# A change to a kernel

A Trainium2 kernel in Tile for eight cores. Each change is traced through the code before it is run; then its result is given, and at the end why.

## The inputs

From the reference program:

~~~python
kernel_name = 'mk_adaln_d2_jaxref_r8_f7acf5'
~~~

The reference program's inputs, by name, type and shape, before any split over the cores:

~~~text
L0_attn_x: bfloat16 [2, 1024, 256]
L0_attn_Wq: bfloat16 [256, 256]
L0_attn_bq: bfloat16 [256]
L0_attn_Wk: bfloat16 [256, 256]
L0_attn_bk: bfloat16 [256]
L0_attn_Wv: bfloat16 [256, 256]
L0_attn_bv: bfloat16 [256]
L0_ffn_gate_w: bfloat16 [64, 256]
L0_ffn_gu_w: bfloat16 [64, 128, 256]
L0_ffn_dp_w: bfloat16 [64, 256, 64]
L0_ffn_sh_gate_w: bfloat16 [64, 256]
L0_ffn_sh_up_w: bfloat16 [64, 256]
L0_ffn_sh_down_w: bfloat16 [256, 64]
L0_ffn_sh_gate1_w: bfloat16 [1, 256]
L0_c: bfloat16 [2, 256]
L0_wmod: bfloat16 [256, 1536]
L1_attn_W_query: bfloat16 [256, 256]
L1_attn_W_key: bfloat16 [256, 256]
L1_attn_W_value: bfloat16 [256, 256]
L1_attn_W_out: bfloat16 [256, 256]
L1_attn_b_out: bfloat16 [256]
L1_ffn_W_q: bfloat16 [256, 128]
L1_ffn_keys: bfloat16 [2, 64, 64]
L1_ffn_down_embed: bfloat16 [512, 256]
L1_ffn_up_embed: bfloat16 [512, 256]
L1_ffn_gate_w: bfloat16 [256, 1024]
L1_ffn_up_w: bfloat16 [256, 1024]
L1_ffn_down_w: bfloat16 [1024, 256]
L1_c: bfloat16 [2, 256]
L1_wmod: bfloat16 [256, 1536]
~~~

## The kernel

This version passes the check below. Parts that the changes do not touch are left out, as marked.

~~~python
import numpy as np
import ml_dtypes
from concourse import mybir
import concourse.bass as bass
F32 = mybir.dt.float32
BF = mybir.dt.bfloat16
FH = mybir.dt.float16
AF = mybir.ActivationFunctionType
ALU = mybir.AluOpType
AX = mybir.AxisListType
ALL = ("core_a", "core_b", "hbm")
GROUPS = [list(range(8))]
def input_shard_spec():
    return {
        "L0_attn_x": (None, ALL, None),
        "L0_ffn_gu_w": (ALL, None, None),
        "L0_ffn_dp_w": (ALL, None, None),
    }
def _token_of_slot():
    m = np.arange(128)
    return 2 * (m % 64) + m // 64
def kernel(tc, ins, outs):
    nc = tc.nc
    out = outs[0]
# ... lines 25 to 46 stand in the diff
        nc.scalar.dma_start(out=xo[64:128], in_=xv[1])
        rows = sb.tile([8, 256], BF, name="rows")
        V.memset(rows[:], 0.0)
        identh = sb.tile([128, 128], FH, name="identh")
# ... lines 51 to 106 stand in the diff
        G.memset(mw[:, 0:896], 0.0)
        G.memset(mw[:, 1024:1920], -1e30)
        V.tensor_copy(mw[:, 896:1024], dneg)
        mask0 = sb.tile([128, 1024], BF, name="mask0")
        V.tensor_copy(mask0[:], mw[:, bass.ds((7 - pid) * 128, 1024)])
        ones1 = sb.tile([1, 128], BF, name="ones1")
        V.memset(ones1[:], 1.0)
# ... lines 114 to 117 left out
        colsp = small(BF)
        for t in range(2):
            PE.transpose(colsp[:, 8 * t:8 * t + 8], rows[0:8, 128 * t:128 * t + 128], ident[0:8, 0:8])
        cols = sb.tile([128, 2, 8], F32, name="cols")
        V.tensor_copy(cols[:].rearrange("p t c -> p (t c)"), colsp[:, 0:16])
        ct = sb.tile([128, 2, 4], F32, name="ct")
        S.activation(ct[:], cols[:, :, 0:4], AF.Tanh, scale=0.5)
        sc = sb.tile([128, 2, 4], F32, name="sc")
        V.scalar_tensor_tensor(out=sc[:], in0=ct[:], scalar=1.0, in1=cols[:, :, 0:4], op0=ALU.add, op1=ALU.mult)
        sch = sb.tile([128, 2, 4], FH, name="sch")
        V.tensor_scalar(out=sch[:], in0=sc[:], scalar1=0.5, scalar2=None, op0=ALU.mult)
        scb = sb.tile([128, 2, 4, 128], FH, name="scb")
        V.tensor_copy(scb[:], sch[:].unsqueeze(3).to_broadcast([128, 2, 4, 128]))
# ... lines 131 to 137 stand in the diff
                for kt in range(2):
                    PE.matmul(p[:, 2 * blk:2 * blk + 2], wmod[L][:, kt, 128 * blk:128 * blk + 128],
# ... lines 140 to 161 stand in the diff
                V.scalar_tensor_tensor(out=t[:, gi].rearrange("p b f -> p (b f)"), in0=s[:], scalar=-1.0, in1=a[:],
                                       op0=ALU.add, op1=ALU.mult)
        def layernorm(x_ap, name):
            st = wk.tile([128, 6], F32, name="lnst")
            V.bn_stats(out=st[:], in_=x_ap)
            mv = wk.tile([128, 2], F32, name="lnmv")
            V.bn_aggr(out=mv[:], in_=st[:])
            ve = wk.tile([128, 1], F32, name="lnve")
            V.tensor_scalar(out=ve[:], in0=mv[:, 1:2], scalar1=1e-5, scalar2=None, op0=ALU.add)
            rs = wk.tile([128, 1], F32, name="lnrs")
            G.tensor_tensor(out=rs[:], in0=ve[:], in1=mhalf[:, 0:1], op=ALU.pow)
            n = wk.tile([128, 256], FH, name="lnn")
            V.tensor_scalar(out=n[:], in0=x_ap, scalar1=mv[:, 0:1], scalar2=rs[:], op0=ALU.subtract, op1=ALU.mult)
            return n
        def normT(n, L, which, b, name, natural=False):
            p = small(FH)
            for kt in range(2):
                PE.transpose(p[:, 128 * kt:128 * kt + 128], n[:, 128 * kt:128 * kt + 128], identh[:])
            hT = wk.tile([128, 2, 128], FH, name=name)
            so, co = (0, 2) if which == 0 else (6, 8)
            for kt in range(2):
                o = hT[:, kt, :]
                i = p[:, 128 * kt:128 * kt + 128]
                if natural:
                    o = o.rearrange("p (u t) -> p t u", t=2)
                    i = i.rearrange("p (t u) -> p t u", t=2)
                if kt == 0:
                    S.activation(o, i, AF.Identity, bias=modc[L][:, so + kt, b:b + 1], scale=modc[L][:, co + kt, b:b + 1])
                else:
                    V.tensor_scalar(out=o, in0=i, scalar1=modc[L][:, co + kt, b:b + 1],
                                    scalar2=modc[L][:, so + kt, b:b + 1], op0=ALU.mult, op1=ALU.add)
            return hT
        def bcast(dst, src, stream, **kw):
            with tc.collective(replica_groups=GROUPS, shared_outs=[dst], sems=1, stream=stream) as cc:
# ... lines 196 to 263 stand in the diff
        shT = sb.tile([128, 2, 128], BF, name="shT")
        shdT = sb.tile([64, 256], BF, name="shdT")
        Mk = sb.tile([128, 2, 2, 128], FH, name="Mk")
        deT = sb.tile([128, 2, 512], BF, name="deT")
        def prep_router():
            p = small(BF, 1024)
            for kt in range(2):
                PE.transpose(p[:, 64 * kt:64 * kt + 64], gwn[:, 128 * kt:128 * kt + 128], ident[0:64, 0:64])
            V.tensor_copy(gwT[:].rearrange("p a b -> p (a b)"), p[:, 0:128])
        def prep_experts():
            i = 0
            for kt in range(2):
                for q in range(2):
                    p = small(BF, 1024)
# ... lines 278 to 290 left out
            for t in range(2):
# ... lines 292 to 296 left out
                else:
                    S.copy(dT[:, :, :, t], p[:, 0:512].rearrange("p (j q) -> p j q", j=4))
            p = small(BF, 1024)
            for kt in range(2):
                PE.transpose(p[:, 128 * kt:128 * kt + 128], shn[:, 128 * kt:128 * kt + 128], ident)
                PE.transpose(p[0:64, 256 + 128 * kt:384 + 128 * kt], shdn[:, kt, :], ident)
# ... lines 303 to 305 left out
        def prep_l1():
            G.memset(wqk[:], 0.0)
            for kt in range(2):
                for i in range(2):
                    G.tensor_copy(wqk[:, kt, :, i, :, 0:16], wqkv[:, kt, i, :].rearrange("p (s h d) -> p s h d", s=8, h=2))
# ... lines 311 to 317 stand in the diff
                for t in range(2):
                    for h in range(2):
                        c0 = 128 * kt + 64 * t
                        PE.matmul(ph[h][:, c0:c0 + 64], wqT[64 * h:64 * h + 64, 128 * kt:128 * kt + 128],
                                  keys[64 * h:64 * h + 64, t, :], start=True, stop=True)
            for h in range(2):
                S.copy(Mk[:].rearrange("p a b c -> p (a b) c")[:, :, 64 * h:64 * h + 64], ph[h][:, 0:256].rearrange("p (a c) -> p a c", c=64))
            for kt in range(2):
                p = small(BF, 1024)
                for q in range(4):
                    PE.transpose(p[:, 128 * q:128 * q + 128], den[:, q, 128 * kt:128 * kt + 128], ident)
                S.copy(deT[:, kt, :], p[:, 0:512])
        Wb = [sb.tile([128, 4, 1024], FH, name=f"Wb{b}") for b in range(2)]
        shp = [sb.tile([64, 128], FH, name=f"shp{b}") for b in range(2)]
        hT2s = []
        def stage_b(b):
            n = layernorm(x1[b][:], "n2")
            hT = normT(n, 0, 1, b, "hTb")
            hT2s.append(hT)
            bcast(HT[b][:], hT[:].rearrange("p a c -> p (a c)"), f"s{b}", repeat="R p f -> S p R f")
            p = small()
            for kt in range(2):
                PE.matmul(p[:, 0:64], hT[:, kt, :], gwT[:, kt, :], start=(kt == 0), stop=(kt == 1))
            lg = wk.tile([128, 64], F32, name="lg")
            V.tensor_copy(lg[:], p[:, 0:64])
            m8 = wk.tile([128, 8], F32, name="m8")
            V.max(out=m8[:], in_=lg[:])
            nm = wk.tile([128, 1], F32, name="nmb")
            V.tensor_scalar(out=nm[:], in0=m8[:, 0:1], scalar1=-1.0, scalar2=None, op0=ALU.mult)
            e = wk.tile([128, 64], F32, name="eb")
            S.activation(e[:], lg[:], AF.Exp, bias=nm[:])
            w = wk.tile([128, 64], F32, name="wb_")
            ws = wk.tile([128, 1], F32, name="wsb")
            V.scalar_tensor_tensor(out=w[:], in0=lg[:], scalar=m8[:, 7:8], in1=e[:], op0=ALU.is_ge, op1=ALU.mult, accum_out=ws[:])
            rw = wk.tile([128, 1], F32, name="rwb")
            V.reciprocal(out=rw[:], in_=ws[:])
            wh = wk.tile([128, 64], FH, name="whb")
            V.tensor_scalar(out=wh[:], in0=w[:], scalar1=rw[:], scalar2=None, op0=ALU.mult)
            pw = small(FH)
            PE.transpose(pw[0:64, 0:128], wh[:], identh[:])
            wT = wk.tile([64, 128], FH, name="wTb")
            V.tensor_copy(wT[:], pw[0:64, 0:128])
            wdst = wd[b][:, :].rearrange("e (r f) -> e r f", r=8)
            bcast(wdst, wT[:], f"s{b}", rearrange="R (S e) f -> S e R f")
            wsrc = wd[b][:, :].rearrange("(j e) f -> e j f", e=2)
            for e2 in range(2):
                nc.sync.dma_start(out=Wb[b][64 * e2:64 * e2 + 64], in_=wsrc[e2].partition_broadcast(64))
            p = small()
            for i in range(3):
                for kt in range(2):
                    lhs = g1b[:, kt, :] if i == 2 else shT[:, kt, 64 * i:64 * i + 64]
                    PE.matmul(p[0:64, 128 * i:128 * i + 128], lhs, hT[:, kt, :], start=(kt == 0), stop=(kt == 1))
# ... lines 370 to 382 stand in the diff
                for j in range(4):
                    gu = big()
                    for g in range(2):
# ... lines 386 to 396 stand in the diff
                        for j in range(4):
                            PE.matmul(dp[:, 256 * r2:256 * r2 + 256], inter[:, j, 128 * (rr + r2):128 * (rr + r2) + 128],
                                      dT[:, j].rearrange("p q t -> p (q t)"), start=(j == 0), stop=(j == 3))
                    r = 4 * c + rr
                    S.copy(part[b][:, r:r + 2, :].rearrange("p a b -> p (a b)"), dp[:])
            bcast(RB[b][:], part[b][:], f"s{b}", rearrange="R p S f -> S p R f")
        def stage_c2(b):
            p = small()
            PE.matmul(p[:, 0:256], shp[b][:], shdT[:], start=True, stop=False)
            for r in range(8):
                PE.matmul(p[:, 0:256], identh[:], RB[b][:, r, :], start=False, stop=(r == 7))
            t = wk.tile([128, 256], F32, name="t2", tag="tf")
            V.tensor_tensor(out=t[:], in0=p[:, 0:256], in1=modg[0][:, 1, b, :], op=ALU.mult)
            V.tensor_tensor(out=x2[b][:], in0=t[:], in1=x1[b][:], op=ALU.add)
        Qd = [sb.tile([64, 8, 128], FH, name=f"Qd{b}") for b in range(2)]
        Kd = [sb.tile([64, 8, 128], FH, name=f"Kd{b}") for b in range(2)]
        Vd = [sb.tile([128, 8, 34], FH, name=f"Vd{b}") for b in range(2)]
        vsrc = [sb.tile([128, 8, 2, 17], FH, name=f"vsrc{b}") for b in range(2)]
        for b in range(2):
            G.memset(vsrc[b][:], 1.0)
        Cd = [sb.tile([128, 8, 32], FH, name=f"Cd{b}") for b in range(2)]
        x3 = [sb.tile([128, 256], F32, name=f"x3{b}") for b in range(2)]
        def stage_d1(b):
            n = layernorm(x2[b][:], "n3")
            hT = normT(n, 1, 0, b, "hTd")
            qk = wk.tile([128, 8, 128], FH, name="qkd", tag="p16", bufs=6)
            p = big()
# ... lines 424 to 431 stand in the diff
            V.tensor_copy(vsrc[b][:, :, :, 0:16], pv[:, 0:256].rearrange("p (s h d) -> p s h d", s=8, h=2))
# ... lines 433 to 457 stand in the diff
            ctx = wk.tile([128, 8, 2, 16], FH, name="ctxd")
            V.tensor_tensor(out=ctx[:], in0=cv[:, :, :, 0:16], in1=rc[:].unsqueeze(3).to_broadcast([128, 8, 2, 16]), op=ALU.mult)
            bcast(Cd[b][:], ctx[:].rearrange("p q h d -> p q (h d)"), f"s{b}", rearrange="R p S f -> S p R f")
        def stage_d3(b):
            p = small(FH)
# ... lines 463 to 474 stand in the diff
        H4 = [HT[b][:].rearrange("p a c -> p (a c)").rearrange("p (k c) -> p k c", k=2) for b in range(2)]
        hT4s = []
        ysum = []
        def stage_e1(b):
            n = layernorm(x3[b][:], "n4")
            hT = normT(n, 1, 1, b, f"hTe{b}", natural=True)
            hT4s.append(hT)
            bcast(H4[b], hT[:], f"s{b}", repeat="R p k c -> S p k (R c)")
        def hperm(ap):
            return ap
        mid = [sb.tile([128, 8, 128], FH, name=f"mid{b}") for b in range(2)]
        sA = [sb.tile([128, 512], F32, name=f"sA{b}") for b in range(2)]
        def slots(hT, kt):
            return hT[:, kt, :].rearrange("p (u t) -> p t u", t=2)
# ... lines 489 to 508 stand in the diff
            for t in range(2):
                hsel = wk.tile([128, 2, 64], FH, name="hsel")
                V.tensor_copy(hsel[:], H4[t][:, :, bass.ds(512 * b + 64 * pid, 64)])
# ... lines 512 to 520 left out
            nm = wk.tile([128, 2], F32, name="nme")
            for t in range(2):
                V.max(out=t8[:, t, :], in_=rr[:, t, :])
            V.tensor_scalar(out=nm[:], in0=t8[:, :, 0], scalar1=-1.0, scalar2=None, op0=ALU.mult)
            for t in range(2):
                S.activation(ex[:, t, :], rr[:, t, :], AF.Exp, bias=nm[:, t:t + 1])
                S.activation(e8[:, t, :], t8[:, t, :], AF.Exp, bias=nm[:, t:t + 1])
            cmb = wk.tile([128, 8, 8], F32, name="cmbe")
            V.tensor_tensor(out=cmb[:], in0=e8[:, 0, :].unsqueeze(2).to_broadcast([128, 8, 8]),
                            in1=e8[:, 1, :].unsqueeze(1).to_broadcast([128, 8, 8]), op=ALU.mult)
            top = wk.tile([128, 8], F32, name="tope")
            V.max(out=top[:], in_=cmb[:].rearrange("p a b -> p (a b)"))
# ... lines 533 to 544 stand in the diff
            V.tensor_tensor(out=dz[:], in0=Z[:], in1=sw[:], op=ALU.subtract)
            V.tensor_tensor(out=W[:, 511:512], in0=W[:, 511:512], in1=dz[:], op=ALU.add)
            a = wk.tile([128, 512], FH, name="ae", tag="slc", bufs=3)
            V.scalar_tensor_tensor(out=a[:], in0=W[:], scalar=rz[:], in1=sA[b][:], op0=ALU.mult, op1=ALU.mult)
            pt = small(FH)
            for q in range(4):
                PE.transpose(pt[:, 128 * q:128 * q + 128], a[:, 128 * q:128 * q + 128], identh[:])
            aT = wk.tile([128, 4, 128], FH, name="aTe")
            S.copy(aT[:].rearrange("p a b -> p (a b)"), pt[:])
            y = small()
            for blk in range(8):
                PE.matmul(y[:, 0:256], mid[b][:, blk, :], dw1[:, blk, :], start=(blk == 0), stop=False)
            for q in range(4):
                PE.matmul(y[:, 0:256], aT[:, q, :], ue[:, q, :], start=False, stop=(q == 3))
            t = wk.tile([128, 256], F32, name="t4", tag="tf")
# ... lines 560 to 579 stand in the diff
        stage_c(0)
        stage_c2(0)
        stage_c(1)
# ... lines 583 to 595 left out
~~~

## The check

Each version is built for the chip and then run in the instruction-level simulator with its race detector on. The run must end, and the outputs must be finite and agree with the reference within bounds. A version can fail by a data race, a semaphore race, a deadlock, NaN or inf, wrong values, a read of memory that it has not written, or a refusal by the build. The simulator fills memory that was never written with NaN and refuses most reads of bytes that still belong to an earlier tile. Tile gives a tile its slot at its first write; tiles of one tag take their slots in the order in which the code first writes them, while other ready work may be reordered; a deadlock over slots is found when the kernel is built.

## Change 1, to the kernel above

~~~diff
--- before.py
+++ after.py
@@ -25,22 +25,39 @@
     V, S, G, PE = nc.vector, nc.scalar, nc.gpsimd, nc.tensor
     tok = _token_of_slot()
     diag_neg = np.where(tok[None, :] > tok[:, None], -1e30, 0.0).astype(ml_dtypes.bfloat16)
-    keep01 = (tok[None, :] >= tok[:, None]).astype(ml_dtypes.bfloat16)
+    diag_negT = np.ascontiguousarray(diag_neg.T)
     ident_np = np.eye(128).astype(ml_dtypes.bfloat16)
-    consts = np.concatenate([ident_np, diag_neg, keep01], axis=1)
+    consts = np.concatenate([ident_np, diag_neg, diag_negT], axis=1)
     consts_d = nc.inline_tensor(consts, name="consts_tab")
     identh_d = nc.inline_tensor(np.eye(128).astype(np.float16), name="identh_tab")
+    aug_np = np.zeros((128, 1), np.float32)
+    aug_np[[80, 112], 0] = 1.0
+    augb_d = nc.inline_tensor(aug_np, name="aug_tab")
     wd = [nc.dram_tensor(f"wd{b}", [8, 1024], FH) for b in range(2)]
     with (
         tc.sbuf_pool(name="sb", bufs=1) as sb,
         tc.sbuf_pool(name="wk", bufs=2) as wk,
         tc.psum_pool(name="psb", bufs=2) as psb,
         tc.psum_pool(name="pss", bufs=4) as pss,
+        tc.manual_schedule(engines={mybir.EngineType.SP}),
     ):
         def big(dt=F32, n=1024):
             return psb.tile([128, n], dt, name="big", tag="big")
         def small(dt=F32, n=512):
             return pss.tile([128, n], dt, name="small", tag="small")
+        warm = sb.tile([128, 2], F32, name="warm")
+        V.memset(warm[:], 0.0)
+        S.activation(warm[:], warm[:], AF.Exp)
+        junk = sb.tile([1, 64], FH, name="junk")
+        ngate = [0]
+        def gate(ap):
+            i = ngate[0]
+            ngate[0] += 1
+            nc.sync.dma_start(out=junk[0:1, i:i + 1], in_=ap)
+        def kt_load(name, ap, ncols):
+            t = sb.tile([128, 2, ncols], BF, name=name)
+            nc.sync.dma_start(out=t[:], in_=ap.rearrange("(t p) c -> p t c", p=128))
+            return t
         xo = sb.tile([128, 2, 256], BF, name="xo")
         xv = ins["L0_attn_x"].rearrange("b (p t) f -> t p b f", t=2)
         nc.sync.dma_start(out=xo[0:64], in_=xv[0])
@@ -51,56 +68,56 @@
         nc.scalar.dma_start(out=identh[:], in_=identh_d[:])
         cst = sb.tile([128, 384], BF, name="cst")
         nc.sync.dma_start(out=cst[:], in_=consts_d[:])
-        ident, dneg, keep = cst[:, 0:128], cst[:, 128:256], cst[:, 256:384]
-        nc.sync.dma_start(out=rows[0:2, :], in_=ins["L0_c"][:, :])
-        nc.sync.dma_start(out=rows[2:4, :], in_=ins["L1_c"][:, :])
+        ident, dneg, dnegT = cst[:, 0:128], cst[:, 128:256], cst[:, 256:384]
+        nc.scalar.dma_start(out=rows[0:2, :], in_=ins["L0_c"][:, :])
+        nc.scalar.dma_start(out=rows[2:4, :], in_=ins["L1_c"][:, :])
         nc.scalar.dma_start(out=rows[4:5, :], in_=ins["L0_attn_bq"].rearrange("(o f) -> o f", o=1))
-        nc.scalar.dma_start(out=rows[5:6, :], in_=ins["L0_attn_bk"].rearrange("(o f) -> o f", o=1))
         nc.scalar.dma_start(out=rows[6:7, :], in_=ins["L0_ffn_sh_gate1_w"][:, :])
         bvrow = sb.tile([1, 512], BF, name="bvrow")
-        nc.scalar.dma_start(out=bvrow[:, 0:256], in_=ins["L0_attn_bv"].rearrange("(o f) -> o f", o=1))
-        nc.scalar.dma_start(out=bvrow[:, 256:512], in_=ins["L1_attn_b_out"].rearrange("(o f) -> o f", o=1))
-        def kload(name, ap, ncols, eng):
-            t = sb.tile([128, 2, ncols], BF, name=name)
-            eng.dma_start(out=t[:], in_=ap.rearrange("(t p) c -> p t c", p=128))
-            return t
-        wmod = []
         w0 = sb.tile([128, 2, 1536], BF, name="wmod0")
         wm0v = ins["L0_wmod"].rearrange("(t p) c -> p t c", p=128)
         nc.sync.dma_start(out=w0[:, :, 0:512], in_=wm0v[:, :, 0:512])
-        wq = kload("wq", ins["L0_attn_Wq"], 256, nc.sync)
-        wkk = kload("wkk", ins["L0_attn_Wk"], 256, nc.scalar)
-        wv = kload("wv", ins["L0_attn_Wv"], 256, nc.scalar)
-        nc.sync.dma_start(out=w0[:, :, 512:1536], in_=wm0v[:, :, 512:1536])
+        wq = kt_load("wq", ins["L0_attn_Wq"], 256)
+        wkk = kt_load("wkk", ins["L0_attn_Wk"], 256)
+        nc.sync.dma_start(out=bvrow[:, 0:256], in_=ins["L0_attn_bv"].rearrange("(o f) -> o f", o=1))
+        nc.sync.dma_start(out=bvrow[:, 256:512], in_=ins["L1_attn_b_out"].rearrange("(o f) -> o f", o=1))
+        wv = kt_load("wv", ins["L0_attn_Wv"], 256)
+        nc.sync.dma_start(out=w0[:, :, 512:768], in_=wm0v[:, :, 512:768])
         gwn = sb.tile([64, 256], BF, name="gwn")
         nc.sync.dma_start(out=gwn[:], in_=ins["L0_ffn_gate_w"][:, :])
         gun = sb.tile([128, 8, 256], BF, name="gun")
-        nc.sync.dma_start(out=gun[:], in_=ins["L0_ffn_gu_w"].rearrange("e g h -> g e h"))
         dpn = sb.tile([128, 8, 2, 64], BF, name="dpn")
-        nc.sync.dma_start(out=dpn[:], in_=ins["L0_ffn_dp_w"].rearrange("e (p t) i -> p e t i", t=2))
         shn = sb.tile([128, 256], BF, name="shn")
-        nc.sync.dma_start(out=shn[0:64, :], in_=ins["L0_ffn_sh_gate_w"][:, :])
-        nc.sync.dma_start(out=shn[64:128, :], in_=ins["L0_ffn_sh_up_w"][:, :])
         shdn = sb.tile([128, 2, 64], BF, name="shdn")
-        nc.sync.dma_start(out=shdn[:], in_=ins["L0_ffn_sh_down_w"].rearrange("(t p) i -> p t i", p=128))
-        w1 = kload("wmod1", ins["L1_wmod"], 1536, nc.sync)
+        def loads_2():
+            nc.sync.dma_start(out=w0[:, :, 768:1536], in_=wm0v[:, :, 768:1536])
+            nc.sync.dma_start(out=shn[0:64, :], in_=ins["L0_ffn_sh_gate_w"][:, :])
+            nc.sync.dma_start(out=shn[64:128, :], in_=ins["L0_ffn_sh_up_w"][:, :])
+            nc.sync.dma_start(out=shdn[:], in_=ins["L0_ffn_sh_down_w"].rearrange("(t p) i -> p t i", p=128))
+        def loads_3():
+            nc.sync.dma_start(out=gun[:], in_=ins["L0_ffn_gu_w"].rearrange("e g h -> g e h"))
+            nc.sync.dma_start(out=dpn[:], in_=ins["L0_ffn_dp_w"].rearrange("e (p t) i -> p e t i", t=2))
+        w1 = sb.tile([128, 2, 1536], BF, name="wmod1")
         wmod = [w0, w1]
         wqkv = sb.tile([128, 2, 3, 256], BF, name="wqkv")
-        for i, nm in enumerate(("query", "key", "value")):
-            nc.sync.dma_start(out=wqkv[:, :, i, :], in_=ins["L1_attn_W_" + nm].rearrange("(t p) c -> p t c", p=128))
-        wo = kload("wo", ins["L1_attn_W_out"], 256, nc.sync)
-        wqn = kload("wqn", ins["L1_ffn_W_q"], 128, nc.sync)
         keys = sb.tile([128, 2, 64], BF, name="keys")
-        for h in range(2):
-            nc.sync.dma_start(out=keys[64 * h:64 * h + 64], in_=ins["L1_ffn_keys"].rearrange("t d k -> d t k"))
         den = sb.tile([128, 4, 256], BF, name="den")
-        nc.sync.dma_start(out=den[:], in_=ins["L1_ffn_down_embed"].rearrange("(t p) h -> p t h", p=128))
-        gw1 = kload("gw1", ins["L1_ffn_gate_w"], 1024, nc.sync)
-        uw1 = kload("uw1", ins["L1_ffn_up_w"], 1024, nc.sync)
         dw1 = sb.tile([128, 8, 256], BF, name="dw1")
-        nc.sync.dma_start(out=dw1[:], in_=ins["L1_ffn_down_w"].rearrange("(t p) h -> p t h", p=128))
         ue = sb.tile([128, 4, 256], BF, name="ue")
-        nc.sync.dma_start(out=ue[:], in_=ins["L1_ffn_up_embed"].rearrange("(t p) h -> p t h", p=128))
+        late = {}
+        def loads_4():
+            for i, nm in enumerate(("query", "key", "value")):
+                nc.sync.dma_start(out=wqkv[:, :, i, :], in_=ins["L1_attn_W_" + nm].rearrange("(t p) c -> p t c", p=128))
+            nc.sync.dma_start(out=w1[:], in_=ins["L1_wmod"].rearrange("(t p) c -> p t c", p=128))
+            late["wo"] = kt_load("wo", ins["L1_attn_W_out"], 256)
+            late["wqn"] = kt_load("wqn", ins["L1_ffn_W_q"], 128)
+            for h in range(2):
+                nc.sync.dma_start(out=keys[64 * h:64 * h + 64], in_=ins["L1_ffn_keys"].rearrange("t d k -> d t k"))
+            nc.sync.dma_start(out=den[:], in_=ins["L1_ffn_down_embed"].rearrange("(t p) h -> p t h", p=128))
+            late["gw1"] = kt_load("gw1", ins["L1_ffn_gate_w"], 1024)
+            late["uw1"] = kt_load("uw1", ins["L1_ffn_up_w"], 1024)
+            nc.sync.dma_start(out=dw1[:], in_=ins["L1_ffn_down_w"].rearrange("(t p) h -> p t h", p=128))
+            nc.sync.dma_start(out=ue[:], in_=ins["L1_ffn_up_embed"].rearrange("(t p) h -> p t h", p=128))
         pid = V.partition_id()
         HT = [sb.tile([128, 8, 256], FH, name=f"HT{b}") for b in range(2)]
         mw = HT[1][:].rearrange("p a c -> p (a c)").bitcast(BF)[:, 0:1920]
@@ -131,7 +148,7 @@
         g1b = sb.tile([128, 2, 64], BF, name="g1b")
         V.tensor_copy(g1b[:], cols[:, :, 6:7].to_broadcast([128, 2, 64]))
         modc = [None, None]
-        modg = [None, None]
+        modg = [sb.tile([128, 2, 2, 256], F32, name=f"modg{L}") for L in range(2)]
         def mod_cols(L, lo, hi, t):
             p = small()
             for blk in range(lo, hi):
@@ -140,22 +157,21 @@
                               sch[:, kt, 2 * L:2 * L + 2], start=(kt == 0), stop=(kt == 1))
             V.tensor_copy(t[:, lo:hi, :].rearrange("p a b -> p (a b)"), p[:, 2 * lo:2 * hi])
             V.tensor_scalar(out=t[:, lo + 2:lo + 4, :], in0=t[:, lo + 2:lo + 4, :], scalar1=1.0, scalar2=None, op0=ALU.add)
-        def mod_prep(L):
-            t = sb.tile([128, 12, 2], F32, name=f"modc{L}")
-            modc[L] = t
-            mod_cols(L, 0, 4, t)
-            mod_cols(L, 6, 10, t)
-        def mod_gates(L):
-            t = sb.tile([128, 2, 2, 256], F32, name=f"modg{L}")
-            modg[L] = t
-            for gi in range(2):
+        def mod_prep(L, parts=((0, 4), (6, 10))):
+            if modc[L] is None:
+                modc[L] = sb.tile([128, 12, 2], F32, name=f"modc{L}")
+            for lo, hi in parts:
+                mod_cols(L, lo, hi, modc[L])
+        def mod_gates(L, which=(0, 1)):
+            t = modg[L]
+            for gi in which:
                 p = small()
                 for b in range(2):
                     for kt in range(2):
                         PE.matmul(p[:, 256 * b:256 * b + 256], scb[:, kt, 2 * L + b, :],
                                   wmod[L][:, kt, 512 + 768 * gi:768 + 768 * gi], start=(kt == 0), stop=(kt == 1))
-                a = wk.tile([128, 512], F32, name="mga", tag="f512", bufs=4)
-                s = wk.tile([128, 512], F32, name="mgs", tag="f512", bufs=4)
+                a = wk.tile([128, 512], F32, name="mga", tag="f512", bufs=3)
+                s = wk.tile([128, 512], F32, name="mgs", tag="f512", bufs=3)
                 S.activation(a[:], p[:], AF.Abs)
                 V.tensor_scalar(out=s[:], in0=p[:], scalar1=0.0, scalar2=2.0, op0=ALU.is_ge, op1=ALU.mult)
                 V.tensor_scalar(out=a[:], in0=a[:], scalar1=0.25, scalar2=None, op0=ALU.max)
@@ -196,68 +212,99 @@
                 (r,) = cc.sems
                 inc = cc.remote_dma_broadcast_einops(dst, src, remote_sem=r, **kw)
                 cc.wait_inc(r, inc, acquire=[dst])
-        KTs = [sb.tile([128, 8, 256], FH, name=f"KT{b}") for b in range(2)]
-        Vs = [sb.tile([128, 8, 256], FH, name=f"Va{b}") for b in range(2)]
+        NN = [sb.tile([128, 8, 256], FH, name=f"NN{b}") for b in range(2)]
+        NT = [sb.tile([128, 8, 256], FH, name=f"NT{b}") for b in range(2)]
         x1 = [sb.tile([128, 256], F32, name=f"x1{b}") for b in range(2)]
-        mod_prep(0)
+        xg = [sb.tile([128, 256], F32, name=f"xg{b}") for b in range(2)]
+        wkT = sb.tile([128, 2, 256], BF, name="wkT")
         QTs = []
+        hTa = []
         def stage_a1(b):
             n = layernorm(xo[:, b, :], f"n{b}")
-            hT = normT(n, 0, 0, b, "hTa")
-            kT = wk.tile([128, 2, 128], FH, name="kTa")
-            p = small()
-            for m in range(2):
-                for kt in range(2):
-                    PE.matmul(p[:, 128 * m:128 * m + 128], wkk[:, kt, 128 * m:128 * m + 128], hT[:, kt, :],
-                              start=(kt == 0), stop=(kt == 1))
-            for m in range(2):
-                S.activation(kT[:, m, :], p[:, 128 * m:128 * m + 128], AF.Identity, bias=cols[:, m, 5:6])
-            bcast(KTs[b][:], kT[:].rearrange("p a c -> p (a c)"), f"s{b}", repeat="R p f -> S p R f")
-            p = small()
-            PE.matmul(p[:, 0:256], ones1[:], bvrow[:, 0:256], start=True, stop=False)
-            for kt in range(2):
-                PE.matmul(p[:, 0:256], hT[:, kt, :], wv[:, kt, :], start=False, stop=(kt == 1))
-            vv = wk.tile([128, 256], FH, name="vva")
-            V.tensor_copy(vv[:], p[:, 0:256])
-            bcast(Vs[b][:], vv[:], f"s{b}", repeat="R p f -> S p R f")
-            qT = wk.tile([128, 2, 128], FH, name="qTa")
+            bcast(NN[b][:], n[:], f"s{b}", repeat="R p f -> S p R f")
+            p = small(FH)
+            for kt in range(2):
+                PE.transpose(p[:, 128 * kt:128 * kt + 128], n[:, 128 * kt:128 * kt + 128], identh[:])
+            nT = wk.tile([128, 256], FH, name="nTa", tag="t16", bufs=8)
+            V.tensor_copy(nT[:], p[:, 0:256])
+            bcast(NT[b][:], nT[:], f"s{b}", repeat="R p f -> S p R f")
+            hTa.append(nT)
+        def stage_a_wk():
+            p = small(BF, 1024)
+            for kt in range(2):
+                for m in range(2):
+                    PE.transpose(p[:, 256 * m + 128 * kt:256 * m + 128 * kt + 128], wkk[:, kt, 128 * m:128 * m + 128], ident)
+            V.tensor_copy(wkT[:].rearrange("p a b -> p (a b)"), p[:, 0:512])
+        def stage_aq(b):
+            hT = wk.tile([128, 2, 128], FH, name="hTa", tag="t16", bufs=8)
+            for kt in range(2):
+                V.tensor_scalar(out=hT[:, kt, :], in0=hTa[b][:, 128 * kt:128 * kt + 128], scalar1=modc[0][:, 2 + kt, b:b + 1],
+                                scalar2=modc[0][:, kt, b:b + 1], op0=ALU.mult, op1=ALU.add)
+            q1 = wk.tile([128, 2, 128], FH, name="q1a", tag="t16", bufs=8)
             p = small()
             for m in range(2):
                 for kt in range(2):
                     PE.matmul(p[:, 128 * m:128 * m + 128], wq[:, kt, 128 * m:128 * m + 128], hT[:, kt, :],
                               start=(kt == 0), stop=(kt == 1))
+            V.tensor_scalar(out=q1[:, 0, :], in0=p[:, 0:128], scalar1=cols[:, 0, 4:5], scalar2=None, op0=ALU.add)
+            S.activation(q1[:, 1, :], p[:, 128:256], AF.Identity, bias=cols[:, 1, 4:5])
+            q2 = wk.tile([128, 2, 128], FH, name="q2a", tag="t16", bufs=8)
+            p = small()
             for m in range(2):
-                V.tensor_scalar(out=qT[:, m, :], in0=p[:, 128 * m:128 * m + 128], scalar1=cols[:, m, 4:5],
-                                scalar2=None, op0=ALU.add)
-            QTs.append(qT)
+                for kt in range(2):
+                    PE.matmul(p[:, 128 * m:128 * m + 128], wkT[:, kt, 128 * m:128 * m + 128], q1[:, kt, :],
+                              start=(kt == 0), stop=(kt == 1))
+            V.tensor_scalar(out=q2[:, 0, :], in0=p[:, 0:128], scalar1=modc[0][:, 2, b:b + 1], scalar2=None, op0=ALU.mult)
+            S.activation(q2[:, 1, :], p[:, 128:256], AF.Identity, scale=modc[0][:, 3, b:b + 1])
+            QTs.append(q2)
+        def stage_ag(b):
+            sab = wk.tile([128, 2, 128], FH, name="sab", tag="t16", bufs=8)
+            V.tensor_copy(sab[:], modc[0][:, 0:2, b:b + 1].to_broadcast([128, 2, 128]))
+            p = small()
+            PE.matmul(p[:, 0:256], ones1[:], bvrow[:, 0:256], start=True, stop=False)
+            for kt in range(2):
+                PE.matmul(p[:, 0:256], sab[:, kt, :], wv[:, kt, :], start=False, stop=(kt == 1))
+            t = wk.tile([128, 256], F32, name="tga", tag="tf")
+            V.tensor_tensor(out=t[:], in0=p[:, 0:256], in1=modg[0][:, 0, b, :], op=ALU.mult)
+            G.tensor_tensor(out=xg[b][:], in0=t[:], in1=xo[:, b, :], op=ALU.add)
         def stage_a2(b):
             sp = big()
             for c in range(2):
                 PE.matmul(sp[:, 512 * c:512 * c + 512], ident, mask0[:, 512 * c:512 * c + 512], start=True, stop=False)
                 for kt in range(2):
                     PE.matmul(sp[:, 512 * c:512 * c + 512], QTs[b][:, kt, :],
-                              KTs[b][:, 4 * c:4 * c + 4, 128 * kt:128 * kt + 128], start=False, stop=(kt == 1))
+                              NT[b][:, 4 * c:4 * c + 4, 128 * kt:128 * kt + 128], start=False, stop=(kt == 1))
             mx = wk.tile([128, 1], F32, name="mxa")
             V.tensor_reduce(out=mx[:], in_=sp[:], op=ALU.max, axis=AX.X)
             nm = wk.tile([128, 1], F32, name="nma")
             V.tensor_scalar(out=nm[:], in0=mx[:], scalar1=-1.0 / 16, scalar2=None, op0=ALU.mult)
             P = wk.tile([128, 1024], FH, name="Pa", tag="p16", bufs=6)
-            dn = wk.tile([128, 1], F32, name="dna")
-            S.activation(P[:], sp[:], AF.Exp, bias=nm[:], scale=1.0 / 16, accum_out=dn[:])
-            rd = wk.tile([128, 1], F32, name="rda")
-            V.reciprocal(out=rd[:], in_=dn[:])
+            dn = wk.tile([128, 2], F32, name="dna")
             PT = wk.tile([128, 8, 128], FH, name="PTa", tag="p16", bufs=6)
             pt = big(FH)
-            for k in range(8):
-                PE.transpose(pt[:, 128 * k:128 * k + 128], P[:, 128 * k:128 * k + 128], identh[:])
-            V.tensor_copy(PT[:, 0:4].rearrange("p a b -> p (a b)"), pt[:, 0:512])
-            S.copy(PT[:, 4:8].rearrange("p a b -> p (a b)"), pt[:, 512:1024])
             yp = small()
-            for k in range(8):
-                PE.matmul(yp[:, 0:256], PT[:, k, :], Vs[b][:, k, :], start=(k == 0), stop=(k == 7))
+            for c in range(2):
+                S.activation(P[:, 512 * c:512 * c + 512], sp[:, 512 * c:512 * c + 512], AF.Exp, bias=nm[:], scale=1.0 / 16,
+                             accum_out=dn[:, c:c + 1])
+                for k in range(4 * c, 4 * c + 4):
+                    PE.transpose(pt[:, 128 * k:128 * k + 128], P[:, 128 * k:128 * k + 128], identh[:])
+                V.tensor_copy(PT[:, 4 * c:4 * c + 4].rearrange("p a b -> p (a b)"), pt[:, 512 * c:512 * c + 512])
+            ds = wk.tile([128, 1], F32, name="dsa")
+            V.tensor_tensor(out=ds[:], in0=dn[:, 0:1], in1=dn[:, 1:2], op=ALU.add)
+            rd = wk.tile([128, 1], F32, name="rda")
+            V.reciprocal(out=rd[:], in_=ds[:])
+            for m in range(2):
+                for k in range(8):
+                    PE.matmul(yp[:, 128 * m:128 * m + 128], NN[b][:, k, 128 * m:128 * m + 128], PT[:, k, :], start=(k == 0), stop=(k == 7))
+            pn = wk.tile([128, 2, 128], FH, name="pna", tag="t16", bufs=8)
+            V.tensor_scalar(out=pn[:, 0, :], in0=yp[:, 0:128], scalar1=modc[0][:, 2, b:b + 1], scalar2=None, op0=ALU.mult)
+            S.activation(pn[:, 1, :], yp[:, 128:256], AF.Identity, scale=modc[0][:, 3, b:b + 1])
+            y2 = small()
+            for kt in range(2):
+                PE.matmul(y2[:, 0:256], pn[:, kt, :], wv[:, kt, :], start=(kt == 0), stop=(kt == 1))
             t = wk.tile([128, 256], F32, name="tya", tag="tf")
-            V.scalar_tensor_tensor(out=t[:], in0=yp[:, 0:256], scalar=rd[:], in1=modg[0][:, 0, b, :], op0=ALU.mult, op1=ALU.mult)
-            V.tensor_tensor(out=x1[b][:], in0=t[:], in1=xo[:, b, :], op=ALU.add)
+            V.scalar_tensor_tensor(out=t[:], in0=y2[:, 0:256], scalar=rd[:], in1=modg[0][:, 0, b, :], op0=ALU.mult, op1=ALU.mult)
+            V.tensor_tensor(out=x1[b][:], in0=t[:], in1=xg[b][:], op=ALU.add)
         gT = sb.tile([128, 2, 4, 2, 2, 64], BF, name="gT")
         dT = sb.tile([128, 4, 128, 2], BF, name="dT")
         gwT = sb.tile([128, 2, 64], BF, name="gwT")
@@ -311,7 +358,7 @@
             p = small(BF, 1024)
             wqT = sb.tile([128, 256], BF, name="wqT")
             for kt in range(2):
-                PE.transpose(p[:, 128 * kt:128 * kt + 128], wqn[:, kt, :], ident)
+                PE.transpose(p[:, 128 * kt:128 * kt + 128], late["wqn"][:, kt, :], ident)
             S.copy(wqT[:], p[:, 0:256])
             ph = [small(), small()]
             for kt in range(2):
@@ -370,13 +417,15 @@
             sg = wk.tile([64, 128], F32, name="sgb")
             S.activation(sg[:], p[0:64, 256:384], AF.Tanh, scale=0.5)
             sl = wk.tile([64, 128], F32, name="slb")
-            S.activation(sl[:], p[0:64, 0:128], AF.Silu)
+            S.activation(sl[:], p[0:64, 0:128], AF.Tanh, scale=0.5)
+            t1 = wk.tile([64, 128], F32, name="tshb1")
+            V.scalar_tensor_tensor(out=t1[:], in0=sl[:], scalar=1.0, in1=p[0:64, 0:128], op0=ALU.add, op1=ALU.mult)
             t = wk.tile([64, 128], F32, name="tshb")
-            V.scalar_tensor_tensor(out=t[:], in0=sg[:], scalar=1.0, in1=sl[:], op0=ALU.add, op1=ALU.mult)
-            V.scalar_tensor_tensor(out=shp[b][:], in0=p[0:64, 128:256], scalar=0.5, in1=t[:], op0=ALU.mult, op1=ALU.mult)
-        part = Vs
-        RB = KTs
-        x2 = [sb.tile([128, 256], F32, name=f"x2{b}") for b in range(2)]
+            V.scalar_tensor_tensor(out=t[:], in0=sg[:], scalar=1.0, in1=t1[:], op0=ALU.add, op1=ALU.mult)
+            V.scalar_tensor_tensor(out=shp[b][:], in0=p[0:64, 128:256], scalar=0.25, in1=t[:], op0=ALU.mult, op1=ALU.mult)
+        part = NN
+        RB = NT
+        x2 = xg
         def stage_c(b):
             for c in range(2):
                 inter = wk.tile([128, 4, 512], FH, name="inter")
@@ -386,11 +435,13 @@
                         for kt in range(2):
                             PE.matmul(gu[:, 512 * g:512 * g + 512], gT[:, kt, j, g].rearrange("p e i -> p (e i)"),
                                       HT[b][:, 4 * c:4 * c + 4, 128 * kt:128 * kt + 128], start=(kt == 0), stop=(kt == 1))
+                    th = wk.tile([128, 512], F32, name="thc", bufs=3)
+                    S.activation(th[:], gu[:, 0:512], AF.Tanh, scale=0.5)
                     sl = wk.tile([128, 512], FH, name="slc", bufs=3)
-                    S.activation(sl[:], gu[:, 0:512], AF.Silu)
-                    m1 = wk.tile([128, 512], FH, name="m1c", bufs=4)
-                    V.tensor_tensor(out=m1[:], in0=gu[:, 512:1024], in1=sl[:], op=ALU.mult)
-                    V.tensor_tensor(out=inter[:, j, :], in0=m1[:], in1=Wb[b][:, j, 512 * c:512 * c + 512], op=ALU.mult)
+                    V.scalar_tensor_tensor(out=sl[:], in0=th[:], scalar=1.0, in1=gu[:, 0:512], op0=ALU.add, op1=ALU.mult)
+                    V.scalar_tensor_tensor(out=inter[:, j, :], in0=gu[:, 512:1024], scalar=0.5, in1=sl[:], op0=ALU.mult, op1=ALU.mult)
+                    (G if j % 2 else V).tensor_tensor(out=inter[:, j, :], in0=inter[:, j, :],
+                                                      in1=Wb[b][:, j, 512 * c:512 * c + 512], op=ALU.mult)
                 for rr in range(0, 4, 2):
                     dp = small()
                     for r2 in range(2):
@@ -424,8 +475,8 @@
             for s in range(8):
                 for kt in range(2):
                     PE.matmul(p[:, 128 * s:128 * s + 128], wqk[:, kt, s].rearrange("p i h d -> p (i h d)"), hT[:, kt, :], start=(kt == 0), stop=(kt == 1))
-            V.tensor_copy(qk[:, 0:4].rearrange("p a b -> p (a b)"), p[:, 0:512])
-            S.copy(qk[:, 4:8].rearrange("p a b -> p (a b)"), p[:, 512:1024])
+            V.tensor_scalar(out=qk[:, 0:4].rearrange("p a b -> p (a b)"), in0=p[:, 0:512], scalar1=augb[:, 0:1], scalar2=None, op0=ALU.add)
+            S.activation(qk[:, 4:8].rearrange("p a b -> p (a b)"), p[:, 512:1024], AF.Identity, bias=augb[:, 0:1])
             pv = small()
             for kt in range(2):
                 PE.matmul(pv[:, 0:256], hT[:, kt, :], wqkv[:, kt, 2, :], start=(kt == 0), stop=(kt == 1))
@@ -433,25 +484,51 @@
             bcast(Qd[b][:], qk[0:64], f"s{b}", rearrange="R p S f -> S p R f")
             bcast(Kd[b][:], qk[64:128], f"s{b}", rearrange="R p S f -> S p R f")
             bcast(Vd[b][:], vsrc[b][:].rearrange("p s h d -> p s (h d)"), f"s{b}", rearrange="R p S f -> S p R f")
+        augb = sb.tile([128, 1], F32, name="augb")
+        nc.scalar.dma_start(out=augb[:], in_=augb_d[:])
+        nmx = [sb.tile([128, 2, 32], FH, name=f"nmx{i}") for i in range(3)]
+        for t in nmx:
+            G.memset(t[:], 0.0)
         def stage_d2(b):
             cp = small()
             PE.matmul(cp[:, 0:272], zrow[:, 0:128], zrow[:, 0:272], start=True, stop=False)
-            for kb in range(8):
-                nq = 1024 - 128 * kb
+            for qb in range(8):
+                nk = qb + 1
+                pm = wk.tile([128, 2, 2], F32, name="pmd", bufs=3)
+                nch = (nk + 3) // 4
+                for ch in range(nch):
+                    kbs = range(4 * ch, min(nk, 4 * ch + 4))
+                    w = 128 * len(kbs)
+                    for h in range(2):
+                        rl = slice(32 * h, 32 * h + 17)
+                        sp = small()
+                        diag = kbs[-1] == qb
+                        PE.matmul(sp[:, 0:w], Qd[b][rl, qb, :], Kd[b][rl, kbs[0]:kbs[-1] + 1, :], start=True, stop=not diag)
+                        if diag:
+                            PE.matmul(sp[:, w - 128:w], ident, dneg, start=False, stop=True)
+                        V.tensor_reduce(out=pm[:, h, ch:ch + 1], in_=sp[:, 0:w], op=ALU.max, axis=AX.X)
+                nx = nmx[qb % 3]
+                if nch == 2:
+                    V.scalar_tensor_tensor(out=nx[:, :, 16], in0=pm[:, :, 0], scalar=1.0, in1=pm[:, :, 1], op0=ALU.mult, op1=ALU.max)
+                    V.tensor_scalar(out=nx[:, :, 16], in0=nx[:, :, 16], scalar1=-1.0, scalar2=None, op0=ALU.mult)
+                else:
+                    V.tensor_scalar(out=nx[:, :, 16], in0=pm[:, :, 0], scalar1=-1.0, scalar2=None, op0=ALU.mult)
+                mr = small()
+                PE.matmul(mr[0:64, 0:128], nx[:].rearrange("p h c -> p (h c)"), identh[:], start=True, stop=True)
+                qa = wk.tile([64, 128], FH, name="qad", bufs=3)
+                V.tensor_tensor(out=qa[:], in0=mr[0:64, 0:128], in1=Qd[b][:, qb, :], op=ALU.add)
                 for h in range(2):
-                    sp = big()
-                    rl = slice(32 * h, 32 * h + 16)
-                    for q0 in range(0, nq, 512):
-                        w = min(512, nq - q0)
-                        PE.matmul(sp[:, q0:q0 + w], Kd[b][rl, kb, :],
-                                  Qd[b][rl, kb + q0 // 128:kb + (q0 + w) // 128, :], start=True, stop=True)
-                    P = wk.tile([128, 1024], BF, name="Pd", tag="p16", bufs=6)
-                    S.activation(P[:, 0:nq], sp[:, 0:nq], AF.Exp, scale=0.25)
-                    G.tensor_tensor(out=P[:, 0:128], in0=P[:, 0:128], in1=keep, op=ALU.mult)
-                    for qb in range(kb, 8):
+                    rl = slice(32 * h, 32 * h + 17)
+                    st = big()
+                    for kb in range(nk):
+                        PE.matmul(st[:, 128 * kb:128 * kb + 128], Kd[b][rl, kb, :], qa[rl, :], start=True, stop=(kb < qb))
+                    PE.matmul(st[:, 128 * qb:128 * qb + 128], ident, dnegT, start=False, stop=True)
+                    P = wk.tile([128, 1024], FH, name="Pd", tag="p16", bufs=6)
+                    S.activation(P[:, 0:128 * nk], st[:, 0:128 * nk], AF.Exp, scale=0.25)
+                    for kb in range(nk):
                         c0 = 34 * qb + 17 * h
-                        PE.matmul(cp[:, c0:c0 + 17], P[:, 128 * (qb - kb):128 * (qb - kb) + 128],
-                                  Vd[b][:, kb, 17 * h:17 * h + 17], start=False, stop=(kb == 7 and h == 1))
+                        PE.matmul(cp[:, c0:c0 + 17], P[:, 128 * kb:128 * kb + 128],
+                                  Vd[b][:, kb, 17 * h:17 * h + 17], start=False, stop=(qb == 7 and kb == 7 and h == 1))
             cv = cp[:, 0:272].rearrange("p (q h d) -> p q h d", q=8, h=2)
             rc = wk.tile([128, 8, 2], F32, name="rcd")
             V.reciprocal(out=rc[:], in_=cv[:, :, :, 16])
@@ -463,12 +540,12 @@
             cf = Cd[b][:].rearrange("p r f -> p (r f)")
             for kt in range(2):
                 PE.transpose(p[:, 128 * kt:128 * kt + 128], cf[:, 128 * kt:128 * kt + 128], identh[:])
-            cT = wk.tile([128, 2, 128], FH, name="cTd")
+            cT = wk.tile([128, 2, 128], FH, name="cTd", tag="t16", bufs=8)
             V.tensor_copy(cT[:].rearrange("p a b -> p (a b)"), p[:, 0:256])
             po = small()
             PE.matmul(po[:, 0:256], ones1[:], bvrow[:, 256:512], start=True, stop=False)
             for kt in range(2):
-                PE.matmul(po[:, 0:256], cT[:, kt, :], wo[:, kt, :], start=False, stop=(kt == 1))
+                PE.matmul(po[:, 0:256], cT[:, kt, :], late["wo"][:, kt, :], start=False, stop=(kt == 1))
             t = wk.tile([128, 256], F32, name="t3", tag="tf")
             V.tensor_tensor(out=t[:], in0=po[:, 0:256], in1=modg[1][:, 0, b, :], op=ALU.mult)
             V.tensor_tensor(out=x3[b][:], in0=t[:], in1=x2[b][:], op=ALU.add)
@@ -489,20 +566,27 @@
         def stage_e2(b):
             hT = hT4s[b]
             g, u = big(), big()
-            for wt, dst in ((gw1, g), (uw1, u)):
+            for wt, dst in ((late["gw1"], g), (late["uw1"], u)):
                 for blk in range(8):
                     for kt in range(2):
                         PE.matmul(dst[:, 128 * blk:128 * blk + 128], wt[:, kt, 128 * blk:128 * blk + 128],
                                   slots(hT, kt), start=(kt == 0), stop=(kt == 1))
             sl = wk.tile([128, 1024], FH, name="sle", tag="p16", bufs=6)
-            S.activation(sl[:], g[:], AF.Silu)
-            V.tensor_tensor(out=mid[b][:].rearrange("p a c -> p (a c)"), in0=u[:], in1=sl[:], op=ALU.mult)
+            for c in range(2):
+                cs = slice(512 * c, 512 * c + 512)
+                th = wk.tile([128, 512], F32, name="the", tag="thc", bufs=3)
+                S.activation(th[:], g[:, cs], AF.Tanh, scale=0.5)
+                V.scalar_tensor_tensor(out=sl[:, cs], in0=th[:], scalar=1.0, in1=g[:, cs], op0=ALU.add, op1=ALU.mult)
+                V.scalar_tensor_tensor(out=mid[b][:, 4 * c:4 * c + 4].rearrange("p a c -> p (a c)"), in0=u[:, cs], scalar=0.5,
+                                       in1=sl[:, cs], op0=ALU.mult, op1=ALU.mult)
             pa = small()
-            hs = wk.tile([128, 2, 128], FH, name="hse")
+            hs = wk.tile([128, 2, 128], FH, name="hse", tag="t16", bufs=8)
             for kt in range(2):
                 V.tensor_copy(hs[:, kt, :].rearrange("p (t u) -> p t u", t=2), slots(hT, kt))
                 PE.matmul(pa[:], hs[:, kt, :], deT[:, kt, :], start=(kt == 0), stop=(kt == 1))
-            S.activation(sA[b][:], pa[:], AF.Silu)
+            th = wk.tile([128, 512], F32, name="the2", tag="thc", bufs=3)
+            S.activation(th[:], pa[:], AF.Tanh, scale=0.5)
+            V.scalar_tensor_tensor(out=sA[b][:], in0=th[:], scalar=1.0, in1=pa[:], op0=ALU.add, op1=ALU.mult)
         pidv = V.snap(pid) if False else pid
         def stage_e3(b):
             rp = small()
@@ -533,12 +617,14 @@
             Z = wk.tile([128, 1], F32, name="Ze")
             V.tensor_reduce(out=Z[:], in_=top[:], op=ALU.add, axis=AX.X)
             rz = wk.tile([128, 1], F32, name="rze")
-            V.reciprocal(out=rz[:], in_=Z[:])
-            E = wk.tile([128, 8, 64], F32, name="Ee", tag="f512", bufs=4)
+            z2 = wk.tile([128, 1], F32, name="z2e")
+            V.tensor_scalar(out=z2[:], in0=Z[:], scalar1=2.0, scalar2=None, op0=ALU.mult)
+            V.reciprocal(out=rz[:], in_=z2[:])
+            E = wk.tile([128, 8, 64], F32, name="Ee", tag="f512", bufs=3)
             V.tensor_tensor(out=E[:], in0=ex[:, 0, 0:8].unsqueeze(2).to_broadcast([128, 8, 64]),
                             in1=ex[:, 1, :].unsqueeze(1).to_broadcast([128, 8, 64]), op=ALU.mult)
             Ef = E[:].rearrange("p a b -> p (a b)")
-            W = wk.tile([128, 512], F32, name="We", tag="f512", bufs=4)
+            W = wk.tile([128, 512], F32, name="We", tag="f512", bufs=3)
             sw = wk.tile([128, 1], F32, name="swe")
             V.scalar_tensor_tensor(out=W[:], in0=Ef, scalar=top[:, 7:8], in1=Ef, op0=ALU.is_ge, op1=ALU.mult, accum_out=sw[:])
             dz = wk.tile([128, 1], F32, name="dze")
@@ -560,20 +646,36 @@
             V.tensor_tensor(out=t[:], in0=y[:, 0:256], in1=modg[1][:, 1, b, :], op=ALU.mult)
             xb = wk.tile([128, 256], BF, name="xbe")
             V.tensor_tensor(out=xb[:], in0=t[:], in1=x3[b][:], op=ALU.add)
-            OB = KTs[b][:].bitcast(BF)
+            OB = NT[b][:].bitcast(BF)
             bcast(OB, xb[:], f"s{b}", repeat="R p f -> S p R f")
             ov = out[b].rearrange("(r u t) f -> t u r f", t=2, u=64)
             nc.sync.dma_start(out=ov[0], in_=OB[0:64])
             nc.scalar.dma_start(out=ov[1], in_=OB[64:128])
         stage_a1(0)
         stage_a1(1)
-        mod_gates(0)
+        gate(NN[0][0:1, 0, 0:1])
+        gate(NT[0][0:1, 0, 0:1])
+        loads_2()
+        gate(NN[1][0:1, 0, 0:1])
+        gate(NT[1][0:1, 0, 0:1])
+        loads_3()
+        stage_a_wk()
+        mod_prep(0, ((0, 4),))
+        stage_aq(0)
+        stage_aq(1)
+        mod_gates(0, (0,))
+        stage_ag(0)
+        stage_ag(1)
+        stage_a2(0)
         prep_router()
-        stage_a2(0)
+        mod_prep(0, ((6, 10),))
         stage_a2(1)
+        stage_b(0)
         prep_experts()
-        stage_b(0)
         stage_b(1)
+        gate(HT[1][0:1, 0, 0:1])
+        loads_4()
+        mod_gates(0, (1,))
         mod_prep(1)
         mod_gates(1)
         prep_l1()
~~~

### Trace

1. The diff, hunk by hunk.
 - Head: `keep01` becomes `diag_negT`; new `aug_tab`; `tc.manual_schedule` on SP; new `warm`, `junk`, `gate`, `kt_load`.
 - Loads: `rows[5:6]` is dropped; SP loads are split into `loads_2/3/4` behind gates; `late` holds wo, wqn, gw1, uw1.
 - Modulation: `modg` is allocated up front; `mod_prep` and `mod_gates` take parts; tag `f512` goes from 4 to 3.
 - Stage a: normalised `n` and its transpose are broadcast to `NN`/`NT`; Wk is folded into the query; `xg` and tag `t16` (8 slots) are new.
 - Stages b, c, e2: Silu becomes Tanh; `m1c` is gone; tag `thc` has 3 slots; `part = NN`, `RB = NT`, `x2 = xg`.
 - d1/d2: `augb`, `nmx`, a per-query maximum, 17-row matmuls, `small()` used inside the loop.
 - e3 and tail: `z2`; `OB` on `NT`; a new call order.

2. SP order and loads. Does any consumer precede its load? `mod_cols(0..4)` reads wmod columns 0:512, loaded early. `mod_gates(0,(0,))` reads `512:768`, loaded before the gates. Parts (6,10) read 768:1280 and gate 1 reads 1280:1536; both come from `w0[:, :, 768:1536]` in `loads_2`, called earlier. `prep_experts` follows `loads_2` and `loads_3`. `mod_prep(1)`, `prep_l1`, d3 and e2 all follow `loads_4`, so `late[...]` is filled when read. Closed.

3. Can the fixed SP order hang? The SP sequence is: early loads, gates on NN[0]/NT[0], `loads_2`, gates on NN[1]/NT[1], `loads_3`, Wb loads of b=0 and b=1, gate on HT[1], `loads_4`, output stores of e3. The first gates wait on the broadcasts of `stage_a1`, which need xo, identh and the layernorm only, no later SP load. `stage_b(0)` needs w0 parts and gwn, already queued. The Wb load waits on the `wd` broadcast, which depends on gwT and HT work. The HT[1] gate waits on `stage_b(1)`, which needs nothing from `loads_4`. Every wait points backwards in one order that all cores share. No cycle.

4. A gate reads `NT[b]` by DMA, and peers later write `NT[b]` as `RB[b]`. Can a peer write before that read, or before a2's reads? The destination is declared in `shared_outs=[dst]`, and a collective has ready signals that its peers wait for; the local gate and a2 matmuls are traced accessors of that destination. Moreover a peer's `stage_c(b)` needs every core's HT[b], which follows x1[b], hence a2(b)'s reads. For the gate alone the ready signal is what closes it. `junk` is written at columns 0..4 of 64 and never read.

5. Unwritten bytes. `rows[5]` is not loaded now, but `V.memset(rows[:], 0.0)` covers it and column 5 of `cols` has no printed reader. In d2, `pm[:, h, 1]` is written only if nch=2 and read only in the `nch == 2` branch. `nmx` is fully memset, as is `warm` before its activation. Clean.

6. The algebra of stage a. The score is q·(Wk^T(n·s+sh)+bk); the sh and bk terms are constant per query and cancel in the softmax. `wkT[:, m, 128kt..]` holds output feature m on partitions; the second matmul contracts `wkT[:, kt, 128m..]` with `q1[:, kt]`, giving Wk·q, then multiplies by `modc` columns 2 and 3. NT[b] holds features on partitions and `128*kt` as token block, matching a2's slice. The output: `NN[..128m]` against PT gives P·n transposed; times scale, through wv, times `rd` and gate. The shift and bv part sits in `xg` = gate·(sh·Wv+bv)+xo. Softmax weights sum to one, so the split is exact.

7. Does FH overflow in `pn`? P is at most 1 over 1024 keys, so the sum is bounded by about 1024 times a normalised value and the scale; the range of 65504 is far off. Fine.

8. Tag `t16`, 8 slots: nT0, nT1, hT0, q1, q2 (b=0), hT1, q1, q2 (b=1). The ninth, sab0, needs a freed slot; nT0 is last read by `stage_aq(0)` and its broadcast, both earlier. q2 lives until a2 while sab0, sab1, pn0 and pn1 need four of the slots of nT0, nT1, hT0, q1, hT1, q1. No cycle. Tag `f512` with 3: a, s, a, then s waits for the first a, whose readers do not need it. E, W, E, W in e3: the second W takes E0's slot, freed by W0. Good.

9. PSUM space: big 2×4 KiB plus small 4×2 KiB is 16 KiB, as before. In d2, cp holds one small for the whole stage. Does the loop starve? sp for h=0 and h=1 are freed by `tensor_reduce`, mr by the `qa` add, and none needs a later small. Slots come from a free pool, so three remain in circulation. In a2, sp and pt occupy both bigs; sp is released after both exps, which need no further big. Closed.

10. d2 trips. qk partition is 64i+32h+d, and `aug_np[[80,112]]` is K's row 32h+16, set to 1 after the split to `qk[64:128]`. Q's row 16 is 0, as `wqk` is zeroed there, so the max pass is unaffected. qb=0: nk=1, nch=1, w=128, diag true, mask on 0:128. qb=4: ch 0 covers 0..3 with no diag; ch 1 covers kb 4 and is diag. qb=7: ch 1 covers 4..7, w=512, mask on 384:512. mr is nx transposed, so rows 16 and 48 receive −max; `qa` has it against K's 1. `scale=0.25` applies after subtraction, so exp peaks near 1.

11. Do has_written bits survive in `st`? Each kb matmul uses start=True, which clears the bank's bits but keeps its data. The ident·dnegT matmul with start=False follows the kb=qb matmul, which just set the bits of exactly that block, so it adds. Orientation: st is key by query and `dnegT[k,q] = diag_neg[q,k]`, −1e30 where the key token is later. In cp, zrow sets bits once with start=True, then all add; the final stop is at qb=7, kb=7, h=1. Right.

12. Row tiles: a K=17 matmul at rows 32h and a K=128 ident matmul write the same bank. Is that the collision of different row tiles? The Trainium skill's PSUM page warns of different row tiles of one tiling mode; the K=128 matmul occupies every row group including that one, so it is not a disjoint concurrent tile. The two heads use separate sp and st tiles. No collision follows.

13. Operand legality. `scalar_tensor_tensor` calls in b, c and e2 each take at most one PSUM input: `th`/`sl` lie in SBUF. GpSimd ops (`xg`, odd-j inter) touch SBUF only. `qa` reads mr from PSUM and Qd from SBUF. Row bases are 0 and 32 on both matmul operands. Accumulator outputs dn are fp32. Legal.

14. Tanh constants: silu=0.5·x(1+tanh). Stage c and e2 use 0.5; shp has two such factors, 0.25; sA is doubled and `rz` is 1/(2Z), while `dz` still uses Z. `x2 = xg`: a2 reads xg[b] before c2 writes it. Consistent.

15. Space: thc +6, t16 +4 minus six old tags at 1 KiB, f512 −2, m1c −4, wkT +1, plus about 2.5 KiB of small tiles; growth is small and the total cannot be formed from what is printed.

16. Weighing: no fault was found. The riskiest new access is the gate's read of `NT[b]` against the later remote write; `shared_outs=[dst]` with its ready signal closes it. Next are d2's PSUM groups, closed by step 11. The forecast is a pass.

Verdict before the run: it passes the check (chance of passing: 82 in 100).

### Result

The version read memory that it had not written, or went out of bounds.

~~~text
concourse.bass_interp.WorkerFailure: Worker process crashed during simulation: 2 (exit code 1), 5 (exit code 1), 6 (exit code 1), 8 (exit code 1)
Worker 2 raised RuntimeError: Attempt to read data for sbuf tensor shT_193 (id: 54) accessed memory that's uninitialized
(The other workers' errors are in this exception's `raised`, and on stderr.)
~~~

## Trying a fix

The message names `shT`, a tile with one `sb` slot, read while it still holds nothing. Its printed reader is `stage_b`: `shT[:, kt, 64 * i:64 * i + 64]` is the matmul operand for i = 0 and 1. Its source is `shn`, transposed at the end of `prep_experts()`; the copy into `shT` is likely in left-out lines 303 to 305. Change 1 moved `prep_experts()` behind `stage_b(0)` in the call list. Tile takes dependencies from program order, so these first matmuls have no earlier write to wait for. Step 2 compared `prep_experts` with its loads, not with its reader. The repair must put the write before the first read of `shT`, which a call before `stage_b(0)` does. Splitting off the shared part would touch left-out lines; moving the call does not. `gwT` and `g1b` are written before `stage_b(0)`; the printed readers of `gT`, `dT` and `shdT` come later.

~~~diff
--- before.py
+++ after.py
@@ -671,6 +671,6 @@
         mod_prep(0, ((6, 10),))
         stage_a2(1)
+        prep_experts()
         stage_b(0)
-        prep_experts()
         stage_b(1)
         gate(HT[1][0:1, 0, 0:1])
~~~

With `prep_experts()` first, the matmuls of `stage_b(0)` depend on the write of `shT`. Its inputs come from `loads_2` and `loads_3`, queued on SP before the `Wb` loads and gated only on `stage_a1` broadcasts, so no cycle forms. The call holds no `small()` tile past its own copies and adds no space. The main risk is a second fault that this early crash hid, in the rewritten `stage_d2` or among the remote writes to `NN` and `NT`. Chance of passing: 77 in 100.

The patched version passed the check.

The run confirms that calling `prep_experts()` before `stage_b(0)` ends the failure. No printed line writes `shT`; since only this call moved, the run also bears out that the call makes the write. The patched version was not run on a chip. The patch cures the fault, and no second one showed in the simulator. It gives up the early call of `stage_b(0)`, a part of the change. The closing block of `stage_b` that reads `shT` is another place to mend. That the call holds no `small()` tile past its own copies rests partly on left-out lines.

## Why change 1 failed

The deciding rule is that a tile's write must come before its read in code order; it comes from the code and Tile's dependency tracking. Before the change, `prep_experts()` stood ahead of both calls of `stage_b`, and that protected the read. In the failing order the later write must instead wait for the read.

A chip would be harmed: the matmuls would take whatever bytes lie in the tile, and `shp[0]` would be wrong (not run).

The trace in hindsight. Step 1 recorded "a new call order" and no later step checked every on-chip tile that a moved stage reads against it. Step 2 asked "Does any consumer precede its load?" and tested DMA loads only: "`prep_experts` follows `loads_2` and `loads_3`" is true but looks at what `prep_experts` reads, not at who reads what it writes. Step 3 said that `stage_b(0)` "needs w0 parts and gwn, already queued", which is incomplete: it also needs `shT`, and so `prep_experts()`. Step 5 then closed unwritten bytes with "Clean." after `rows`, `pm`, `nmx` and `warm`; `shT` was never listed. Step 16's "no fault was found" falls with it. Apart from the cause, step 6 misnames an index: in `NT[b]` the offset `128*kt` picks the feature half, while the middle index picks the core whose 128 tokens are read. The slice in `stage_a2` is right all the same.

The printed code was enough to raise the question: `shT` is declared just before the prep functions, `shn` is transposed inside `prep_experts`, and no printed line writes `shT` earlier. The recounts of the tag slots, the mask trips and the Tanh factors hold. The trace named no second fault, and the patched version showed none in the check.

To carry over. When a change reorders calls to stage functions, list the on-chip tiles each moved function reads and check that the function producing each is still called earlier; checking the DMA loads alone does not cover them.
